# A change to a kernel

A Trainium2 kernel in raw Bass. Each change is traced through the code before it is run; then its result is given, and at the end why.

## The kernel

This version passes the check below. Parts that the changes do not touch are left out, as marked.

~~~python
from contextlib import ExitStack
import concourse.bass as bass
from concourse import mybir
ALU = mybir.AluOpType
ACT = mybir.ActivationFunctionType
AX = mybir.AxisListType
F32 = mybir.dt.float32
F32R = mybir.dt.float32r
F16 = mybir.dt.float16
BF16 = mybir.dt.bfloat16
I32 = mybir.dt.int32
U32 = mybir.dt.uint32
P = 128
EPS = 1e-5
TOP_K = 2
MASKED = -1e30
LOWEST = -3e38
def xattn_moe_kernel(nc, x, ctx_tokens, mask, router_t, weights, out):
    B, S, D = x.shape
    E = router_t.shape[2]
    KD = D // P
    F = 192
    FB = F - P
    T = B * S
    NBLK = (TOP_K * T + E * (P - 1)) // P
    NA = TOP_K * B
    WGU = KD * 2 * F
    WA0 = E * WGU
    WCH = (WA0 + E * D) // B
    WBCH = E * D // B
    WHALF = WCH // 2
    SCALE = float(D) ** -0.5
    VALUES = 5
    assert S == P and FB == P // 2 and E * B == P and WCH + WBCH == weights.shape[2]
    xn2_rows = nc.dram_tensor("xn2_rows", (T + P, D), F32).ap()
    with ExitStack() as ctx:
        def sem(name):
            return ctx.enter_context(nc.semaphore(name))
        def sb(name, shape, dt, scope=ctx):
            return scope.enter_context(nc.sbuf_tensor(name, shape, dt))
        def ps(name, shape, dt, scope=ctx):
            return scope.enter_context(nc.psum_tensor(name, shape, dt))
        w_hi = sb("w_hi", [P, WA0 + E * D], F32R)
        w_lo = sb("w_lo", [P, WA0 + E * D], F32R)
        w_rest = sb("w_rest", [P, E * D], F32R)
        x1 = sb("x1", [P, B, D], F32)
        ident = sb("ident", [P, P], F32)
        row_iota = sb("row_iota", [P, P], BF16)
        blk_iota = sb("blk_iota", [P, NBLK], BF16)
        batch_off = sb("batch_off", [P, TOP_K, B], BF16)
        row_id = sb("row_id", [P, 1], F32)
        pad_token = sb("pad_token", [P, 1], F32)
        expert_iota = sb("expert_iota", [P, B, E], F32)
        before_expert = sb("before_expert", [P, E, E], F32)
        before_token = sb("before_token", [P, P], F16)
        before_batch = sb("before_batch", [P, B, E], F16)
        same_expert = sb("same_expert", [P, E], F16)
# ... lines 58 to 61 left out
        valid = sb("valid", [P, B], F32)
        gate_slot = sb("gate_slot", [P, NBLK], F32)
        slot_token = sb("slot_token", [P, NBLK], U32)
        blk_expert = sb("blk_expert", [P, NBLK], I32)
        with ExitStack() as a:
            ctx_in = sb("ctx_in", [P, 4, D], F32, a)
# ... lines 68 to 72 left out
            bias_now = sb("bias_now", [P, 2, P], BF16, a)
            scores = sb("scores", [P, P], F32, a)
            probs = sb("probs", [P, P], F32, a)
            probs_t = sb("probs_t", [P, P], F32, a)
            xn2 = sb("xn2", [P, 2, D], F32, a)
            xn2_t = sb("xn2_t", [P, KD, P], F32, a)
            router_w = sb("router_w", [P, KD, E], F32, a)
            w_stage = sb("w_stage", [P, 2, WCH + WBCH], F32, a)
            bn_a = sb("bn_a", [P, 2, 6], F32, a)
# ... lines 82 to 88 left out
            top = sb("top", [P, 1], F32, a)
# ... lines 90 to 95 left out
            rs2 = sb("rs2", [P, B, E], F32, b)
            not_top = sb("not_top", [P, B, E], F32, b)
            cand = sb("cand", [P, B, E], F32, b)
            top1 = sb("top1", [P, B], F32, b)
            top2 = sb("top2", [P, B], F32, b)
            first1 = sb("first1", [P, B], F32, b)
            first2 = sb("first2", [P, B], F32, b)
            hot1 = sb("hot1", [P, B, E], F32, b)
            hot2 = sb("hot2", [P, B, E], F32, b)
# ... lines 105 to 117 left out
            slot_hl = sb("slot_hl", [P, 2, NA], F32, b)
            slot_blk = sb("slot_blk", [P, NA], BF16, b)
            row_diff = sb("row_diff", [P, NA], F32, b)
# ... lines 121 to 124 left out
            gate_part = sb("gate_part", [P, 3, NA], BF16, b)
# ... lines 126 to 128 left out
            hot_blk = sb("hot_blk", [P, NA, NBLK], BF16, b)
# ... lines 130 to 143 left out
            ps_c = ps("ps_c", [P, KD, P], F32, a)
# ... lines 145 to 148 left out
            ps_router = ps("ps_router", [P, B * E], F32, a)
# ... lines 150 to 159 left out
        const_made = sem("const_made")
# ... lines 161 to 205 left out
        routed = sem("routed")
        sort_step = sem("sort_step")
# ... lines 208 to 214 left out
        hot_val_done = sem("hot_val_done")
# ... lines 216 to 218 left out
        split_step = sem("split_step")
        rows_done = sem("rows_done")
        hot_row_done = sem("hot_row_done")
        hot_blk_done = sem("hot_blk_done")
# ... lines 223 to 243 left out
        def over_batches(eng, step, ahead, behind):
            rounds = (B - 4 - ahead) // 4
            for i in range(-ahead, 4):
                step(0, i)
            with eng.Fori(0, rounds) as r:
                for u in range(4, 8):
                    step(r, u)
            for i in range(4 + 4 * rounds, B + behind):
                step(0, i)
        def on(r, u, shift, n=B):
            return not isinstance(r, int) or 0 <= 4 * r + u + shift < n
        def over_blocks(eng, step, ahead, behind):
            rounds = (NBLK - 4 - ahead) // 2
            for i in range(-ahead, 4):
                step(0, i)
            with eng.Fori(0, rounds) as r:
                for u in range(4, 6):
                    step(r, u)
            for i in range(4 + 2 * rounds, NBLK + behind):
                step(0, i)
        def has(r, u, shift):
            return not isinstance(r, int) or 0 <= u + shift < NBLK
        def wait_alone(eng, signal, value):
            eng.wait_ge(signal, value)
            eng.sem_inc(waits_alone, 1)
        def hot_times(eng, k, value, n):
            return eng.tensor_tensor(hot_val[:, n, k, :], hot_blk[:, n, :],
                                     value.unsqueeze(2).to_broadcast([P, NA // 2, NBLK]), ALU.mult)
        @block.sync
        def _(sp):
            def batch(r, u):
# ... lines 275 to 283 left out
                if isinstance(r, int) and u == -3:
                    sp.dma_start(mask_words[:, :, :], mask.partition_broadcast(P)).then_inc(mask_loaded, 16)
                    sp.dma_start(router_w[:, :, :], router_t).then_inc(router_loaded, 16)
                if on(r, u, 2):
                    for half in range(2):
                        if on(r, u, 0):
                            sp.wait_ge(w_lo_done, 2 * i + half + 1)
                            if half:
                                sp.wait_ge(rest_lo_done, i + 1)
                        piece = (slice(0, WHALF), slice(WHALF, WCH + WBCH))[half]
                        sp.dma_start(w_stage[:, u % 2, piece],
                                     weights[i + 2, :, piece]).then_inc(w_loaded[half][u % 2], 16)
                if isinstance(r, int) and u == -1:
                    sp.wait_ge(zeros_made, 1)
# ... lines 298 to 308 left out
            sp.wait_ge(x1_stored, 16 * (B // 4))
            sp.wait_ge(scattered[0], 16 * ((NBLK + 1) // 2))
            sp.wait_ge(scattered[1], 16 * (NBLK // 2))
        @block.gpsimd
        def _(pool):
            g = nc.gpsimd
            g.memset(minus_half[:, :], -0.5)
            g.memset(eps_col[:, :], EPS).then_inc(const_made, 1)
            g.memset(ident[:, :], 0.0).then_inc(const_made, 1)
            pool.wait_ge(const_made, 2)
            g.affine_select(out=ident[:, :], in_=ident[:, :], compare_op=ALU.not_equal, fill=1.0, base=0,
                            pattern=[[-1, P]], channel_multiplier=1).then_inc(const_made, 1)
            g.memset(xn2[:, 1, :], 0.0).then_inc(zeros_made, 1)
            def batch(r, u):
                i = 4 * r + u
                if on(r, u, 2):
                    pool.wait_ge(mv1_done, i + 3)
                    g.tensor_tensor(var1[:, u % 2:u % 2 + 1], mv1[:, u % 2, 1:2], eps_col[:, :], ALU.add).then_inc(var1_done, 1)
                    pool.wait_ge(var1_done, i + 3)
                    if on(r, u, 1):
                        pool.wait_ge(xn_done, i + 2)
                    g.tensor_tensor(rstd1[:, :], var1[:, u % 2:u % 2 + 1], minus_half[:, :], ALU.pow).then_inc(rstd1_done, 1)
                if on(r, u, 0):
                    pool.wait_ge(w_hi_done, 2 * i + 1)
                    lower(i, u, 0).then_inc(w_lo_done, 1)
                if on(r, u, -2):
                    pool.wait_ge(mv2_done, i - 1)
                    g.tensor_tensor(var2[:, u % 2:u % 2 + 1], mv2[:, u % 2, 1:2], eps_col[:, :],
                                    ALU.add).then_inc(var2_done, 1)
                    pool.wait_ge(var2_done, i - 1)
                    if on(r, u, -3):
                        pool.wait_ge(xn2_done, i - 2)
                    g.tensor_tensor(rstd2[:, :], var2[:, u % 2:u % 2 + 1], minus_half[:, :], ALU.pow).then_inc(rstd2_done, 1)
                if on(r, u, 0):
                    pool.wait_ge(w_hi_done, 2 * i + 2)
                    lower(i, u, 1).then_inc(w_lo_done, 1)
            def lower(i, u, half):
                piece = bass.ds(i * WCH + half * WHALF, WHALF)
                return g.tensor_tensor(w_lo[:, piece], w_stage[:, u % 2, half * WHALF:(half + 1) * WHALF],
                                       w_hi[:, piece].bitcast(F32), ALU.subtract)
            def sort_constants():
                g.memset(ones16[:, :], 1.0).then_inc(const_made, 1)
                g.iota(row_iota[:, :], [[1, P]], base=0, channel_multiplier=0,
                       allow_small_or_imprecise_dtypes=True).then_inc(const_made, 1)
                g.iota(blk_iota[:, :], [[1, NBLK]], base=0, channel_multiplier=0,
                       allow_small_or_imprecise_dtypes=True).then_inc(const_made, 1)
                g.iota(batch_off[:, :, :], [[0, TOP_K], [P, B]], base=-T, channel_multiplier=0,
                       allow_small_or_imprecise_dtypes=True).then_inc(const_made, 1)
                g.iota(pad_token[:, :], [[0, 1]], base=T, channel_multiplier=1,
                       allow_small_or_imprecise_dtypes=True).then_inc(const_made, 1)
                g.iota(row_id[:, :], [[0, 1]], base=0, channel_multiplier=1,
                       allow_small_or_imprecise_dtypes=True).then_inc(const_made, 1)
                g.iota(expert_iota[:, :, :], [[0, B], [1, E]], base=0, channel_multiplier=0,
                       allow_small_or_imprecise_dtypes=True).then_inc(const_made, 1)
                g.memset(before_expert[:, :, :], 1.0).then_inc(const_made, 1)
                pool.wait_ge(const_made, 11)
                g.affine_select(out=before_expert[:, :, :], in_=before_expert[:, :, :], compare_op=ALU.is_gt,
                                fill=0.0, base=0, pattern=[[1, E], [-1, E]],
                                channel_multiplier=0).then_inc(const_made, 1)
                g.affine_select(out=before_token[:, :], in_=ones16[:, :], compare_op=ALU.is_gt,
                                fill=0.0, base=0, pattern=[[1, P]],
                                channel_multiplier=-1).then_inc(const_made, 1)
                pool.wait_ge(batch_made, 1)
                g.affine_select(out=before_batch[:, :, :], in_=before_batch[:, :, :], compare_op=ALU.is_gt,
                                fill=0.0, base=0, pattern=[[E, B], [0, E]],
                                channel_multiplier=-1).then_inc(batch_made, 1)
            sort_constants()
            over_batches(pool, batch, 2, 3)
            def then(ins):
                ins.then_inc(split_step, 1)
                split[0] += 1
                pool.wait_ge(split_step, split[0])
            split = [0]
            pool.wait_ge(gate_done, 1)
            then(g.tensor_copy(gate_part[:, 0, :], gate[:, :]))
            then(g.tensor_tensor(gate_rest[:, 0, :], gate[:, :], gate_part[:, 0, :], ALU.subtract))
            then(g.tensor_copy(gate_part[:, 1, :], gate_rest[:, 0, :]))
            then(g.tensor_tensor(gate_rest[:, 1, :], gate_rest[:, 0, :], gate_part[:, 1, :], ALU.subtract))
            then(g.tensor_copy(gate_part[:, 2, :], gate_rest[:, 1, :]))
            pool.wait_ge(hot_blk_done, 1)
            for half in range(2):
                n = slice(half * NA // 2, (half + 1) * NA // 2)
                for k in (3, 4):
                    hot = hot_times(g, k, gate_part[:, k - 2, n], n)
                hot.then_inc(hot_val_pool, 1)
            pool.wait_ge(slot_token_done, 1)
            pool.wait_ge(pads_stored, 32)
            pool.wait_ge(xn2_stored[0], 16 * (B // 2))
            pool.wait_ge(xn2_stored[1], 16 * (B // 2))
            def blocks(r, u):
                b = 2 * r + u
                if has(r, u, 3):
                    v = u + 3
                    if has(r, u, 1):
                        pool.wait_ge(gathered[v % 2], 16 * r + 16 * ((v - 2) // 2 + 1))
                        pool.wait_ge(g_turned, b + 2)
                    g.tensor_copy(idx[v % 2][:, :], slot_token[:, bass.ds(b + 3, 1)]).then_inc(idx_done, 1)
                    wait_alone(pool, idx_done, b + 4)
                    g.indirect_dma_start(out=xg[:, v % 2, :], out_offset=None, in_=xn2_rows[:, :],
                                         in_offset=bass.IndirectOffsetOnAxis(ap=idx[v % 2][:, 0:1], axis=0)
                                         ).then_inc(gathered[v % 2], 16)
                if has(r, u, -3):
                    v = u - 3
                    if has(r, u, -5):
                        pool.wait_ge(scattered[v % 2], 16 * r + 16 * ((v - 2) // 2 + 1))
                    g.tensor_copy(idx_out[v % 2][:, :], slot_token[:, bass.ds(b - 3, 1)]).then_inc(idx_out_done, 1)
                    pool.wait_ge(idx_out_done, b - 2)
                    pool.wait_ge(y_done, b - 2)
                    if has(r, u, -4):
                        wait_alone(pool, scattered[(v - 1) % 2], 16 * r + 16 * ((v - 1) // 2 + 1))
                    else:
                        wait_alone(pool, x1_stored, 16 * (B // 4))
                    g.indirect_dma_start(out=out[:, :],
                                         out_offset=bass.IndirectOffsetOnAxis(ap=idx_out[v % 2][:, 0:1], axis=0),
                                         in_=y[:, v % 2, :], in_offset=None,
                                         compute_op=ALU.add).then_inc(scattered[v % 2], 16)
            over_blocks(pool, blocks, 3, 3)
        @block.tensor
        def _(pe):
            t = nc.tensor
            pe.wait_ge(const_made, 3)
            pe.wait_ge(router_loaded, 16)
            def batch(r, u):
# ... lines 432 to 434 left out
                    if on(r, u, -2):
                        pe.wait_ge(pt_ready, i - 1)
                    t.transpose(ps_p[:, 0:P], probs[:, :], ident[:, :]).then_inc(p_turned, 1)
                if on(r, u, 0):
                    pe.wait_ge(xt_ready, i + 1)
                    pe.wait_ge(ct_ready, i + 1)
                    if on(r, u, -1):
                        pe.wait_ge(top_done, i)
                    for k in range(KD):
                        mm = t.matmul(ps_s[:, 0:P], xn_t[:, k, :], ctx_t[:, k, :],
                                      start=(k == 0), stop=(k == KD - 1))
                    mm.then_inc(scored, 1)
                if on(r, u, 1):
                    v = u + 1
                    pe.wait_ge(ctx_loaded[v % 4], 16 * r + 16 * (v // 4 + 1))
                    for k in range(KD):
                        mm = t.transpose(ps_c[:, k, :], ctx_in[:, v % 4, k * P:(k + 1) * P], ident[:, :])
                    mm.then_inc(c_turned, 1)
                    pe.wait_ge(xn_done, i + 2)
                    for k in range(KD):
                        mm = t.transpose(ps_x[:, k, :], xn[:, k * P:(k + 1) * P], ident[:, :])
                    mm.then_inc(x_turned, 1)
                if on(r, u, -4):
                    pe.wait_ge(x2t_ready, i - 3)
                    for k in range(KD):
                        mm = t.matmul(ps_router[:, bass.ds((i - 4) * E, E)], xn2_t[:, k, :], router_w[:, k, :],
                                      start=(k == 0), stop=(k == KD - 1))
                    mm.then_inc(routed, 1)
                if on(r, u, -3):
                    pe.wait_ge(xn2_done, i - 2)
                    for k in range(KD):
                        mm = t.transpose(ps_x2[:, k, :], xn2[:, (u - 3) % 2, k * P:(k + 1) * P], ident[:, :])
                    mm.then_inc(x2_turned, 1)
                if on(r, u, -1):
                    pe.wait_ge(pt_ready, i)
                    if on(r, u, -3):
                        pe.wait_ge(x1_done, i - 2)
                    t.matmul(ps_r[:, (u - 1) % 2, :], probs_t[:, :], ctx_in[:, (u - 1) % 4, :],
                             start=True, stop=True).then_inc(read_out, 1)
            over_batches(pe, batch, 1, 4)
            pe.wait_ge(hot16_done, 1)
            t.matmul(ps_total[:, 0:1], hot16.rearrange("p b e -> p (b e)"), ones16[:, 0:1],
                     start=True, stop=True).then_inc(totaled, 1)
            pe.wait_ge(totals_done, 1)
            pe.wait_ge(batch_made, 2)
            t.matmul(ps_count[:, 0:E], totals[:, :], same_expert[:, :], start=True, stop=True).then_inc(ranked, 1)
            pe.wait_ge(const_made, 13)
            t.matmul(ps_rank[:, 0:P], before_token[:, :], hot16.rearrange("p b e -> p (b e)"),
                     start=True, stop=False)
            t.matmul(ps_rank[:, 0:P], totals[:, :], before_batch.rearrange("p b e -> p (b e)"),
                     start=False, stop=True).then_inc(ranked, 1)
            for n in range(NA):
                pe.wait_ge(hot_row_done, n + 1)
                pe.wait_ge(hot_val_act, n + 1)
                if n % (NA // 2) == 0:
                    pe.wait_ge(hot_val_done, n // (NA // 2) + 1)
                    pe.wait_ge(hot_val_pool, n // (NA // 2) + 1)
                mm = t.matmul(ps_inv[:, 0:VALUES * NBLK], hot_row[:, n, :],
                              hot_val[:, n, :, :].rearrange("p v b -> p (v b)"),
                              start=(n == 0), stop=(n == NA - 1))
            mm.then_inc(inverted, 1)
            pe.wait_ge(w_hi_done, 2 * B)
            pe.wait_ge(w_lo_done, 2 * B)
# ... lines 498 to 500 left out
            def expert_of(b):
                return pe.value_load(blk_expert[0:1, bass.ds(b, 1)], min_val=0, max_val=E - 1)
            def blocks(r, u):
                b = 2 * r + u
# ... lines 505 to 508 left out
                if has(r, u, 0):
# ... lines 510 to 518 left out
                    for k in range(KD):
                        mm = t.matmul(ps_gu[:, u % 2, 0:2 * F], xg_lo[:, u % 2, k, :],
                                      w_hi[:, bass.ds(e * WGU + k * 2 * F, 2 * F)],
                                      start=False, stop=(k == KD - 1))
                    mm.then_inc(gate_up, 1)
                if has(r, u, 2):
                    v = u + 2
# ... lines 526 to 529 left out
                    for k in range(KD):
                        mm = t.transpose(ps_xg[:, v % 2, k, :], xg[:, v % 2, k * P:(k + 1) * P], ident[:, :])
                    mm.then_inc(g_turned, 1)
                if has(r, u, -1):
                    v = u - 1
# ... lines 535 to 538 left out
                    for half in range(2):
                        mm = t.transpose(ps_h[:, v % 2, half * P:(half + 1) * P], hid[:, v % 2, half, :], ident[:, :])
                    mm.then_inc(h_turned, 1)
                if has(r, u, -2):
                    pe.wait_ge(h_hi, b - 1)
# ... lines 544 to 554 left out
                    for n, (lhs, w) in enumerate(products):
                        if n == 3:
                            pe.wait_ge(h_lo, b - 1)
                        mm = t.matmul(ps_y[:, u % 2, :], lhs, w, start=(n == 0), stop=(n == len(products) - 1))
                    mm.then_inc(down, 1)
            over_blocks(pe, blocks, 2, 2)
        @block.scalar
        def _(act):
            s = nc.scalar
            def batch(r, u):
                i = 4 * r + u
                if on(r, u, -1):
                    act.wait_ge(p_turned, i)
                    if on(r, u, -2):
                        act.wait_ge(read_out, i - 1)
                    s.activation(probs_t[:, :], ps_p[:, 0:P], ACT.Copy).then_inc(pt_ready, 1)
                if on(r, u, 0):
                    for half in range(2):
                        act.wait_ge(w_loaded[half][u % 2], 32 * r + 16 * (u // 2 + 1))
                        s.activation(w_hi[:, bass.ds(i * WCH + half * WHALF, WHALF)],
                                     w_stage[:, u % 2, half * WHALF:(half + 1) * WHALF],
                                     ACT.Copy).then_inc(w_hi_done, 1)
                    s.activation(w_rest[:, bass.ds(i * WBCH, WBCH)], w_stage[:, u % 2, WCH:WCH + WBCH],
                                 ACT.Copy).then_inc(rest_hi_done, 1)
                    act.wait_ge(neg_done, i + 1)
                    if on(r, u, -1):
                        act.wait_ge(p_turned, i)
                    s.activation(probs[:, :], scores[:, :], ACT.Exp, bias=neg_top[:, :],
                                 accum_out=psum_p[:, :]).then_inc(exp_done, 1)
                if on(r, u, 1):
                    act.wait_ge(c_turned, i + 2)
                    if on(r, u, 0):
                        act.wait_ge(scored, i + 1)
                    s.activation(ctx_t[:, :, :], ps_c[:, :, :], ACT.Copy).then_inc(ct_ready, 1)
                    act.wait_ge(x_turned, i + 2)
                    s.activation(xn_t[:, :, :], ps_x[:, :, :], ACT.Copy).then_inc(xt_ready, 1)
                    if isinstance(r, int) and u == -1:
                        act.wait_ge(bias_done, 1)
                    s.activation(bias_now[:, (u + 1) % 2, :], bias[:, bass.ds(i + 1, 1), :].rearrange("p o m -> p (o m)"),
                                 ACT.Copy).then_inc(bias_ready, 1)
                if on(r, u, -3):
                    act.wait_ge(x2_turned, i - 2)
                    if on(r, u, -4):
                        act.wait_ge(routed, i - 3)
                    s.activation(xn2_t[:, :, :], ps_x2[:, :, :], ACT.Copy).then_inc(x2t_ready, 1)
            over_batches(act, batch, 1, 3)
            act.wait_ge(gap_done, 1)
            s.activation(exp_d[:, :], gap[:, :], ACT.Exp).then_inc(exp_d_done, 1)
            act.wait_ge(const_made, 1)
            s.activation(silu_probe[:, :], eps_col[:, :], ACT.Silu)
            act.wait_ge(hot_blk_done, 1)
            act.wait_ge(rows_done, 1)
            for n in range(NA):
                s.activation(hot_val[:, n, 1, :], hot_blk[:, n, :], ACT.Copy,
                             scale=row_diff[:, n:n + 1]).then_inc(hot_val_act, 1)
            act.wait_ge(gate_slot_done, 1)
            def blocks(r, u):
                b = 2 * r + u
                if has(r, u, 0):
                    act.wait_ge(gate_up, b + 1)
                    if has(r, u, -2):
                        act.wait_ge(hid_done, b - 1)
                    s.activation(act_g[:, u % 2, :], ps_gu[:, u % 2, 0:F], ACT.Silu).then_inc(silu_done, 1)
                if has(r, u, 2):
                    v = u + 2
                    act.wait_ge(g_turned, b + 3)
                    if has(r, u, 0):
                        act.wait_ge(gate_up, b + 1)
                    s.activation(xg_hi[:, v % 2, :, :], ps_xg[:, v % 2, :, :], ACT.Copy).then_inc(g_hi, 1)
                if has(r, u, -1):
                    v = u - 1
                    act.wait_ge(h_turned, b)
                    if has(r, u, -3):
                        act.wait_ge(down, b - 2)
                    s.activation(hid_hi[:, v % 2, :, :], ps_h[:, v % 2, 0:2 * P],
                                 ACT.Copy).then_inc(h_hi, 1)
                if has(r, u, -2):
                    act.wait_ge(down, b - 1)
                    if has(r, u, -4):
                        act.wait_ge(scattered[u % 2], 16 * r + 16 * ((u - 4) // 2 + 1))
                    s.activation(y[:, u % 2, :], ps_y[:, u % 2, :], ACT.Copy,
                                 scale=gate_slot[:, bass.ds(b - 2, 1)]).then_inc(y_done, 1)
            over_blocks(act, blocks, 2, 2)
        @block.vector
        def _(dve):
            v_ = nc.vector
            dve.wait_ge(const_made, 3)
            with nc.allow_low_precision("zeros and ones"):
                v_.tensor_reduce(same_expert[:, :], ident.rearrange("p (b e) -> p e b", e=E), AX.X,
                                 ALU.add).then_inc(same_made, 1)
            dve.wait_ge(same_made, 1)
            v_.tensor_copy(before_batch[:, :, :],
                           same_expert[:, :].unsqueeze(1).to_broadcast([P, B, E])).then_inc(batch_made, 1)
            def add_readout(i, u):
                dve.wait_ge(factor_done, i - 1)
                dve.wait_ge(read_out, i - 1)
                v_.scalar_tensor_tensor(x1[:, i - 2, :], ps_r[:, u % 2, :], factor[:, u % 2, :],
                                        x1[:, i - 2, :], ALU.mult, ALU.add).then_inc(x1_done, 1)
            def batch(r, u):
                i = 4 * r + u
                last = isinstance(r, int) and u == B + 1
                if on(r, u, -2) and not last:
                    add_readout(i, u)
                if on(r, u, 0):
# ... lines 659 to 662 left out
                    v_.tensor_tensor_reduce(scores[:, :], ps_s[:, 0:P], bias_now[:, u % 2, :], SCALE, LOWEST,
                                            ALU.add, ALU.max, top[:, :]).then_inc(top_done, 1)
                if on(r, u, -2):
                    wait_alone(dve, x1_done, i - 1)
                    v_.bn_stats(bn_b[:, :], x1[:, i - 2, :]).then_inc(bn2_done, 1)
                if on(r, u, 0):
                    dve.wait_ge(top_done, i + 1)
                    v_.tensor_scalar(neg_top[:, :], top[:, :], -1.0, None, ALU.mult).then_inc(neg_done, 1)
                if on(r, u, 3):
                    v = u + 3
# ... lines 673 to 680 left out
                if on(r, u, 2):
# ... lines 682 to 684 left out
                    v_.tensor_scalar(xn[:, :], x1[:, i + 2, :], mv1[:, u % 2, 0:1], rstd1[:, :],
                                     ALU.subtract, ALU.mult).then_inc(xn_done, 1)
                if on(r, u, 0):
                    dve.wait_ge(exp_done, i + 1)
                    v_.reciprocal(inv_p[:, :], psum_p[:, :]).then_inc(inv_done, 1)
                    dve.wait_ge(rest_hi_done, i + 1)
                    v_.tensor_tensor(w_rest[FB:P, bass.ds(i * WBCH, WBCH)], w_stage[FB:P, u % 2, WCH:WCH + WBCH],
                                     w_rest[FB:P, bass.ds(i * WBCH, WBCH)].bitcast(F32),
                                     ALU.subtract).then_inc(rest_lo_done, 1)
                    dve.wait_ge(inv_done, i + 1)
                    v_.tensor_scalar(factor[:, u % 2, :], inv_p[:, :], valid[:, bass.ds(i, 1)], None,
                                     ALU.mult).then_inc(factor_done, 1)
                if isinstance(r, int) and u == -2:
                    dve.wait_ge(mask_loaded, 16)
                    v_.tensor_copy(bias[:, :, :], mask_u8).then_inc(mask_copied, 1)
                    v_.tensor_reduce(valid[:, :], mask_words[:, :, :], AX.X, ALU.max).then_inc(valid_done, 1)
                    dve.wait_ge(mask_copied, 1)
                    v_.tensor_scalar(bias[:, :, :], bias[:, :, :], -MASKED / SCALE,
                                     MASKED / SCALE, ALU.mult, ALU.add).then_inc(bias_done, 1)
                    dve.wait_ge(valid_done, 1)
                    v_.tensor_scalar(valid[:, :], valid[:, :], 1.0, None, ALU.min).then_inc(valid_done, 1)
                    dve.wait_ge(valid_done, 2)
                if isinstance(r, int) and u == B:
                    add_readout(i + 1, u + 1)
                if on(r, u, -2):
                    dve.wait_ge(rstd2_done, i - 1)
                    if isinstance(r, int) and u == 3:
                        dve.wait_ge(pads_stored, 32)
                    if on(r, u, -4):
                        dve.wait_ge(x2_turned, i - 3)
                        dve.wait_ge(xn2_stored[u % 2], 32 * r + 16 * ((u - 4) // 2 + 1))
                    v_.tensor_scalar(xn2[:, u % 2, :], x1[:, i - 2, :], mv2[:, u % 2, 0:1],
                                     rstd2[:, :], ALU.subtract, ALU.mult).then_inc(xn2_done, 1)
            over_batches(dve, batch, 3, 2)
            chain = [0]
            def then(ins):
                chain[0] += 1
                ins.then_inc(sort_step, 1)
                dve.wait_ge(sort_step, chain[0])
            def over_e(m):
                return m.unsqueeze(2).to_broadcast([P, B, E])
            dve.wait_ge(routed, B)
            dve.wait_ge(xn2_stored[0], 16 * (B // 2))
            dve.wait_ge(xn2_stored[1], 16 * (B // 2))
            dve.wait_ge(const_made, 13)
            dve.wait_ge(batch_made, 2)
            rs = ps_router.rearrange("p (b e) -> p b e", e=E)
            then(v_.tensor_reduce(top1[:, :], rs[:, :, :], AX.X, ALU.max))
            then(v_.tensor_tensor(not_top[:, :, :], rs[:, :, :], over_e(top1[:, :]), ALU.is_lt))
            then(v_.scalar_tensor_tensor(cand[:, :, :], not_top[:, :, :], float(E), expert_iota[:, :, :],
                                         ALU.mult, ALU.add))
            then(v_.tensor_reduce(first1[:, :], cand[:, :, :], AX.X, ALU.min))
            then(v_.tensor_tensor(hot1[:, :, :], expert_iota[:, :, :], over_e(first1[:, :]), ALU.is_equal))
            then(v_.scalar_tensor_tensor(rs2[:, :, :], hot1[:, :, :], LOWEST, rs[:, :, :], ALU.mult, ALU.add))
            then(v_.tensor_reduce(top2[:, :], rs2[:, :, :], AX.X, ALU.max))
            then(v_.tensor_tensor(not_top[:, :, :], rs2[:, :, :], over_e(top2[:, :]), ALU.is_lt))
            then(v_.scalar_tensor_tensor(cand[:, :, :], not_top[:, :, :], float(E), expert_iota[:, :, :],
                                         ALU.mult, ALU.add))
            then(v_.tensor_reduce(first2[:, :], cand[:, :, :], AX.X, ALU.min))
            then(v_.tensor_tensor(hot2[:, :, :], expert_iota[:, :, :], over_e(first2[:, :]), ALU.is_equal))
            v_.tensor_tensor(hot16[:, :, :], hot1[:, :, :], hot2[:, :, :], ALU.add).then_inc(hot16_done, 1)
            v_.tensor_tensor(gap[:, :], top2[:, :], top1[:, :], ALU.subtract).then_inc(gap_done, 1)
            dve.wait_ge(totaled, 1)
            v_.tensor_scalar(totals[:, :], ones16[:, :], ps_total[:, 0:1], None, ALU.mult).then_inc(totals_done, 1)
            dve.wait_ge(exp_d_done, 1)
            then(v_.tensor_scalar(denom[:, :], exp_d[:, :], 1.0, None, ALU.add))
            then(v_.reciprocal(gate[:, 0:B], denom[:, :]))
            v_.tensor_tensor(gate[:, B:NA], gate[:, 0:B], exp_d[:, :], ALU.mult).then_inc(gate_done, 1)
            dve.wait_ge(ranked, 1)
            then(v_.tensor_scalar(blocks_i[:, 0, :], ps_count[:, 0:E], float(P - 1), None, ALU.add))
            then(v_.tensor_scalar(blocks_i[:, 1, :], blocks_i[:, 0, :], 7, None, ALU.logical_shift_right))
            then(v_.tensor_copy(blocks_f[:, :], blocks_i[:, 1, :]))
            then(v_.tensor_tensor(start_terms[:, :, :], before_expert[:, :, :],
                                  blocks_f[:, :].unsqueeze(1).to_broadcast([P, E, E]), ALU.mult))
            then(v_.tensor_reduce(start[:, :], start_terms[:, :, :], AX.X, ALU.add))
            dve.wait_ge(ranked, 2)
            then(v_.scalar_tensor_tensor(slot[:, :, :], start[:, :].unsqueeze(1).to_broadcast([P, B, E]), float(P),
                                         ps_rank[:, 0:P].rearrange("p (b e) -> p b e", e=E),
                                         ALU.mult, ALU.add))
            v_.tensor_tensor(picked[:, 0, :, :], hot1[:, :, :], slot[:, :, :], ALU.mult)
            then(v_.tensor_tensor(picked[:, 1, :, :], hot2[:, :, :], slot[:, :, :], ALU.mult))
            then(v_.tensor_reduce(slot_f[:, :], picked.rearrange("p k b e -> p (k b) e"), AX.X, ALU.add))
            then(v_.tensor_copy(slot_i[:, 0, :], slot_f[:, :]))
            v_.tensor_scalar(slot_i[:, 1, :], slot_i[:, 0, :], 7, None, ALU.logical_shift_right)
            then(v_.tensor_scalar(slot_i[:, 2, :], slot_i[:, 0, :], P - 1, None, ALU.bitwise_and))
            v_.tensor_copy(slot_blk[:, :], slot_i[:, 1, :])
            v_.tensor_copy(slot_hl[:, :, :], slot_i[:, 1:3, :]).then_inc(slot_hl_done, 1)
            dve.wait_ge(slot_hl_done, 1)
            v_.tensor_tensor(hot_blk[:, :, :], blk_iota[:, :].unsqueeze(1).to_broadcast([P, NA, NBLK]),
                             slot_blk[:, :].unsqueeze(2).to_broadcast([P, NA, NBLK]),
                             ALU.is_equal).then_inc(hot_blk_done, 1)
            v_.tensor_scalar(row_diff[:, :], slot_hl[:, 1, :], -1.0, row_id[:, :],
                             ALU.mult, ALU.add).then_inc(rows_done, 1)
            dve.wait_ge(hot_blk_done, 1)
            dve.wait_ge(split_step, 1)
            for half in range(2):
                n = slice(half * NA // 2, (half + 1) * NA // 2)
                batches = batch_off.rearrange("p k b -> p (k b)")[:, n]
                hot_times(v_, 0, batches, n)
                hot = hot_times(v_, 2, gate_part[:, 0, n], n)
                hot.then_inc(hot_val_done, 1)
                for row in range(n.start, n.stop):
                    v_.tensor_scalar(hot_row[:, row, :], row_iota[:, :], slot_hl[:, 1, row:row + 1], None,
                                     ALU.is_equal).then_inc(hot_row_done, 1)
            then(v_.tensor_tensor(begun[:, :, :], blk_iota[:, :].unsqueeze(2).to_broadcast([P, NBLK, E - 1]),
                                  start[:, 1:E].unsqueeze(1).to_broadcast([P, NBLK, E - 1]), ALU.is_ge))
            then(v_.tensor_reduce(blk_f[:, :], begun[:, :, :], AX.X, ALU.add))
            v_.tensor_copy(blk_expert[:, :], blk_f[:, :]).then_inc(blk_done, 1)
            dve.wait_ge(inverted, 1)
            def part(k):
                return ps_inv[:, k * NBLK:(k + 1) * NBLK]
            then(v_.tensor_scalar(row_off[:, :], part(1), pad_token[:, :], None, ALU.add))
            v_.tensor_tensor(slot_token[:, :], part(0), row_off[:, :], ALU.add).then_inc(slot_token_done, 1)
            then(v_.tensor_copy(gate_low[:, :], part(4)))
            then(v_.tensor_tensor(gate_low[:, :], part(3), gate_low[:, :], ALU.add))
            v_.tensor_tensor(gate_slot[:, :], part(2), gate_low[:, :], ALU.add).then_inc(gate_slot_done, 1)
            def blocks(r, u):
                b = 2 * r + u
                if has(r, u, 0):
                    dve.wait_ge(silu_done, b + 1)
                    if has(r, u, -2):
                        dve.wait_ge(h_turned, b - 1)
                    v_.tensor_tensor(hid[:, u % 2, 0, :], act_g[:, u % 2, 0:P], ps_gu[:, u % 2, F:F + P],
                                     ALU.mult)
                    v_.tensor_tensor(hid[:, u % 2, 1, :].rearrange("p (h f) -> p h f", h=2),
                                     act_g[:, u % 2, P:F].unsqueeze(1).to_broadcast([P, 2, FB]),
                                     ps_gu[:, u % 2, F + P:2 * F].unsqueeze(1).to_broadcast([P, 2, FB]),
                                     ALU.mult).then_inc(hid_done, 1)
                if has(r, u, 2):
                    v = u + 2
# ... lines 815 to 824 left out
def kernel(x, ctx_2048, mask_BxS2_bk0, L0_ffn_w_gate_router, L0_ffn_w_gate_proj, L0_ffn_w_up_proj,
# ... lines 826 to 830 left out
    P = 128
# ... lines 832 to 834 left out
    B, S, D = x.shape
    E, F, _ = gate.shape
    KD = D // P
# ... lines 838 to 840 left out
    first = dn[:, :P].transpose(1, 0, 2).reshape(P, -1)
# ... lines 842 to 854 left out
    args = [nc.dram_tensor(k, v.shape, mb.dt.from_np(v.dtype), kind="ExternalInput").ap()
            for k, v in arrays.items()]
    out = nc.dram_tensor("out", (B * S + P, D), mb.dt.float32, kind="ExternalOutput").ap()
# ... lines 858 to 861 left out
~~~

## The check

Each version is built for the chip and then run in the instruction-level simulator with its race detector on. The run must end, and the outputs must be finite and agree with the reference within bounds. A version can fail by a data race, a semaphore race, a deadlock, NaN or inf, wrong values, a read of memory that it has not written, or a refusal by the build. The simulator fills memory that was never written with NaN and refuses most reads of bytes that still belong to an earlier tile.

## Change 1, to the kernel above

~~~diff
--- before.py
+++ after.py
@@ -30,6 +30,7 @@
     WBCH = E * D // B
     WHALF = WCH // 2
     SCALE = float(D) ** -0.5
+    EARLY = 12
     VALUES = 5
     assert S == P and FB == P // 2 and E * B == P and WCH + WBCH == weights.shape[2]
     xn2_rows = nc.dram_tensor("xn2_rows", (T + P, D), F32).ap()
@@ -385,10 +386,10 @@
             then(g.tensor_copy(gate_part[:, 1, :], gate_rest[:, 0, :]))
             then(g.tensor_tensor(gate_rest[:, 1, :], gate_rest[:, 0, :], gate_part[:, 1, :], ALU.subtract))
             then(g.tensor_copy(gate_part[:, 2, :], gate_rest[:, 1, :]))
-            pool.wait_ge(hot_blk_done, 1)
             for half in range(2):
+                pool.wait_ge(hot_blk_done, half + 1)
                 n = slice(half * NA // 2, (half + 1) * NA // 2)
-                for k in (3, 4):
+                for k in (2, 3, 4):
                     hot = hot_times(g, k, gate_part[:, k - 2, n], n)
                 hot.then_inc(hot_val_pool, 1)
             pool.wait_ge(slot_token_done, 1)
@@ -602,9 +603,10 @@
             s.activation(exp_d[:, :], gap[:, :], ACT.Exp).then_inc(exp_d_done, 1)
             act.wait_ge(const_made, 1)
             s.activation(silu_probe[:, :], eps_col[:, :], ACT.Silu)
-            act.wait_ge(hot_blk_done, 1)
             act.wait_ge(rows_done, 1)
             for n in range(NA):
+                if n % (NA // 2) == 0:
+                    act.wait_ge(hot_blk_done, n // (NA // 2) + 1)
                 s.activation(hot_val[:, n, 1, :], hot_blk[:, n, :], ACT.Copy,
                              scale=row_diff[:, n:n + 1]).then_inc(hot_val_act, 1)
             act.wait_ge(gate_slot_done, 1)
@@ -721,27 +723,30 @@
                 chain[0] += 1
                 ins.then_inc(sort_step, 1)
                 dve.wait_ge(sort_step, chain[0])
-            def over_e(m):
-                return m.unsqueeze(2).to_broadcast([P, B, E])
+            scores_of = ps_router.rearrange("p (b e) -> p b e", e=E)
+            def choose(first, last):
+                n = slice(first, last)
+                def over_e(m):
+                    return m[:, n].unsqueeze(2).to_broadcast([P, last - first, E])
+                def best(scores, top, first_of, hot):
+                    then(v_.tensor_reduce(top[:, n], scores, AX.X, ALU.max))
+                    then(v_.tensor_tensor(not_top[:, n, :], scores, over_e(top), ALU.is_lt))
+                    then(v_.scalar_tensor_tensor(cand[:, n, :], not_top[:, n, :], float(E), expert_iota[:, n, :],
+                                                 ALU.mult, ALU.add))
+                    then(v_.tensor_reduce(first_of[:, n], cand[:, n, :], AX.X, ALU.min))
+                    then(v_.tensor_tensor(hot[:, n, :], expert_iota[:, n, :], over_e(first_of), ALU.is_equal))
+                best(scores_of[:, n, :], top1, first1, hot1)
+                then(v_.scalar_tensor_tensor(rs2[:, n, :], hot1[:, n, :], LOWEST, scores_of[:, n, :],
+                                             ALU.mult, ALU.add))
+                best(rs2[:, n, :], top2, first2, hot2)
+            dve.wait_ge(const_made, 13)
+            dve.wait_ge(routed, EARLY)
+            choose(0, EARLY)
             dve.wait_ge(routed, B)
+            choose(EARLY, B)
             dve.wait_ge(xn2_stored[0], 16 * (B // 2))
             dve.wait_ge(xn2_stored[1], 16 * (B // 2))
-            dve.wait_ge(const_made, 13)
             dve.wait_ge(batch_made, 2)
-            rs = ps_router.rearrange("p (b e) -> p b e", e=E)
-            then(v_.tensor_reduce(top1[:, :], rs[:, :, :], AX.X, ALU.max))
-            then(v_.tensor_tensor(not_top[:, :, :], rs[:, :, :], over_e(top1[:, :]), ALU.is_lt))
-            then(v_.scalar_tensor_tensor(cand[:, :, :], not_top[:, :, :], float(E), expert_iota[:, :, :],
-                                         ALU.mult, ALU.add))
-            then(v_.tensor_reduce(first1[:, :], cand[:, :, :], AX.X, ALU.min))
-            then(v_.tensor_tensor(hot1[:, :, :], expert_iota[:, :, :], over_e(first1[:, :]), ALU.is_equal))
-            then(v_.scalar_tensor_tensor(rs2[:, :, :], hot1[:, :, :], LOWEST, rs[:, :, :], ALU.mult, ALU.add))
-            then(v_.tensor_reduce(top2[:, :], rs2[:, :, :], AX.X, ALU.max))
-            then(v_.tensor_tensor(not_top[:, :, :], rs2[:, :, :], over_e(top2[:, :]), ALU.is_lt))
-            then(v_.scalar_tensor_tensor(cand[:, :, :], not_top[:, :, :], float(E), expert_iota[:, :, :],
-                                         ALU.mult, ALU.add))
-            then(v_.tensor_reduce(first2[:, :], cand[:, :, :], AX.X, ALU.min))
-            then(v_.tensor_tensor(hot2[:, :, :], expert_iota[:, :, :], over_e(first2[:, :]), ALU.is_equal))
             v_.tensor_tensor(hot16[:, :, :], hot1[:, :, :], hot2[:, :, :], ALU.add).then_inc(hot16_done, 1)
             v_.tensor_tensor(gap[:, :], top2[:, :], top1[:, :], ALU.subtract).then_inc(gap_done, 1)
             dve.wait_ge(totaled, 1)
@@ -770,19 +775,17 @@
             v_.tensor_copy(slot_blk[:, :], slot_i[:, 1, :])
             v_.tensor_copy(slot_hl[:, :, :], slot_i[:, 1:3, :]).then_inc(slot_hl_done, 1)
             dve.wait_ge(slot_hl_done, 1)
-            v_.tensor_tensor(hot_blk[:, :, :], blk_iota[:, :].unsqueeze(1).to_broadcast([P, NA, NBLK]),
-                             slot_blk[:, :].unsqueeze(2).to_broadcast([P, NA, NBLK]),
-                             ALU.is_equal).then_inc(hot_blk_done, 1)
-            v_.tensor_scalar(row_diff[:, :], slot_hl[:, 1, :], -1.0, row_id[:, :],
-                             ALU.mult, ALU.add).then_inc(rows_done, 1)
-            dve.wait_ge(hot_blk_done, 1)
-            dve.wait_ge(split_step, 1)
-            for half in range(2):
-                n = slice(half * NA // 2, (half + 1) * NA // 2)
-                batches = batch_off.rearrange("p k b -> p (k b)")[:, n]
-                hot_times(v_, 0, batches, n)
-                hot = hot_times(v_, 2, gate_part[:, 0, n], n)
-                hot.then_inc(hot_val_done, 1)
+            halves = [slice(half * NA // 2, (half + 1) * NA // 2) for half in range(2)]
+            for n in halves:
+                v_.tensor_tensor(hot_blk[:, n, :], blk_iota[:, :].unsqueeze(1).to_broadcast([P, NA // 2, NBLK]),
+                                 slot_blk[:, n].unsqueeze(2).to_broadcast([P, NA // 2, NBLK]),
+                                 ALU.is_equal).then_inc(hot_blk_done, 1)
+                if n.start == 0:
+                    v_.tensor_scalar(row_diff[:, :], slot_hl[:, 1, :], -1.0, row_id[:, :],
+                                     ALU.mult, ALU.add).then_inc(rows_done, 1)
+            for half, n in enumerate(halves):
+                dve.wait_ge(hot_blk_done, half + 1)
+                hot_times(v_, 0, batch_off.rearrange("p k b -> p (k b)")[:, n], n).then_inc(hot_val_done, 1)
                 for row in range(n.start, n.stop):
                     v_.tensor_scalar(hot_row[:, row, :], row_iota[:, :], slot_hl[:, 1, row:row + 1], None,
                                      ALU.is_equal).then_inc(hot_row_done, 1)
~~~

### Trace

1. The diff, in order.
- A constant `EARLY = 12` is added.
- Pool: the wait on `hot_blk_done` becomes one per half (`half + 1`), and k runs over (2, 3, 4), so Pool also writes `hot_val[:, n, 2, :]` from `gate_part[:, 0, n]`.
- Scalar: the `hot_blk_done` wait moves into the n loop, at n = 0 and n = NA // 2.
- Vector: the top-2 choice is split into `choose(0, EARLY)` after `routed >= EARLY` and `choose(EARLY, B)` after `routed >= B`. It touches `ps_router`, `top1`, `top2`, `not_top`, `cand`, `first1`, `first2`, `hot1`, `hot2`, `rs2`. The `xn2_stored` waits now follow both calls. `const_made >= 13` now precedes them.
- Vector: `hot_blk` is made in two halves with two increments. `row_diff` sits between them. The k = 2 product and the `split_step` wait leave Vector, and `hot_val_done` moves to the k = 0 product.

2. Sizes. The printed asserts give E * B = 128. The value of B is not printed. B = 16 and E = 8 fit `EARLY = 12` and the unrolled trips, and are used below. Then NA = 32 and T = 2048, and NBLK = (4096 + 8 * 127) // 128 = 39. `ps_router` is [P, 128] F32, 512 bytes per partition, which fits one 2 KiB bank. No allocation changes, so no space sum is needed.

3. Do the half counts of `hot_blk_done` hold? Vector increments once per slice: 1 after entries 0..15, 2 after 16..31. Pool at half 0 waits for 1 and reads `hot_blk[:, 0:16, :]`; at half 1 it waits for 2. Scalar at n = 0 waits for 1 and at n = 16 for 2. Vector waits `half + 1` before its own `hot_times`. Each read is covered. All increments come from one in-order queue, so the value 1 can only mean the first half.

4. Is the k = 2 part of `hot_val` complete before PE reads it? Pool's last product in a half is k = 4, and it carries `hot_val_pool`. PE waits `hot_val_pool >= 1` at n = 0 and 2 at n = 16. The k = 2, 3, 4 instructions are on one Pool queue over the same partitions. Each core does its own share in order, and the Trainium skill (GPSIMD Engine Reference) says completion needs all eight cores, so the k = 4 completion covers k = 2. The operand `gate_part[:, 0, n]` was written through `then` with `split_step` waited on. Operands are SBUF BF16, legal for Pool. Vector no longer reads `gate_part`, so its `split_step >= 1` wait is no longer needed there.

5. `hot_val_done` is incremented once per half by the k = 0 product, and PE waits for 1 and 2. `hot_val_act` still rises 32 times. `hot_row_done` rises 32 times. `row_diff` depends on `slot_hl` and `row_id`; Scalar waits `rows_done >= 1` before n = 0. The wait counts agree.

6. Does `choose` compute the same values? For n = 0:12, `over_e(top)` has shape [P, 12, 8], matching `scores_of[:, n, :]`; for n = 12:16 it is [P, 4, 8]. The sequence max, is_lt, candidate index, min, is_equal is the old one, each step waited on through `sort_step`. `rs2[:, n, :]` comes from `hot1` and the scores, as before. `chain[0]` counts 22 instead of 11 by itself. At most one tensor input is in PSUM per instruction: `not_top` reads PSUM scores and the SBUF `top`; `rs2` reads SBUF `hot1` and PSUM. These are legal. `hot16` reads all 16 batches after both calls, and the last `then` has waited.

7. `const_made >= 13` is met by 3 + 8 + 2 Pool increments, all before Pool's batch loop. `expert_iota` is therefore written. No cycle appears: Vector has finished `over_batches` and the missing routings need only PE and Scalar, neither of which waits for the sort before `over_batches` ends.

8. Is scratch memory an issue? `rs2` through `hot2` are in scope `b`, `ctx_in` and `xn2` in scope `a`. The line that opens `b` is left out, as are lines 90 to 95, so whether they alias cannot be fixed. If `b` reuses the base of `a` and begins near `rs2`, the choice buffers take 6 * 512 + 4 * 64 = 3328 bytes. `ctx_in` is 4 * D * 4 bytes, 4096 at D = 256 and 8192 at D = 512. The last PE read of `ctx_in` carries `read_out`, and `add_readout` waited for 16. Those bytes would then be free. With other tensors first in `b`, the buffers could reach `xn2` before the moved `xn2_stored` waits, or `xn2_t` and `router_w` before `routed >= B`. This remains open but unproved.

9. What does PE do while Vector runs `choose(0, EARLY)`? The Vector batch loop ends at u = B + 1 = 17 with `xn2` of batch 15, `xn2_done` = 16. PE takes that in its trip u = 18 (`pe.wait_ge(xn2_done, i - 2)`, 16), transposes into `ps_x2`, then waits in trip 19 for `x2t_ready` = 16 from Scalar. Only then does it issue
`t.matmul(ps_router[:, bass.ds((i - 4) * E, E)], ...)` for i - 4 = 15, columns 120..127. Batch 15's router matmul thus always comes after Vector's last batch instruction. Batches 12..14 may come earlier or not; `routed >= 12` only proves batches 0..11.

10. Vector meanwhile passes `dve.wait_ge(routed, EARLY)` and reads `scores_of[:, 0:12, :]`, columns 0..95, in the max, the is_lt and the `rs2` instructions. Do the bytes overlap? No: PE writes columns 96..127. Is there any order between them? Batch 15's matmul waits for `x2t_ready`, which does not depend on the choice. Vector does not wait for it until `dve.wait_ge(routed, B)`, after the first call. Nothing orders the two.

11. Does disjointness by column suffice? The Trainium skill's PSUM page says it does not: a TensorE write and a VectorE read in one bank and one 32-partition quadrant collide even at disjoint columns, and the guard must go by bank. Both accesses cover all 128 partitions and `ps_router` is one bank. The old code waited `routed >= B` before its first read, which excluded this.

12. Could timing keep them apart? After `xn2_done` = 16, PE needs KD transposes, a Scalar copy and KD matmuls, while Vector issues the reads at positions 1, 2 and 6 of its chain, each followed by a semaphore wait. These spans are of similar size, so the third read can fall on the matmuls. Only a checker that compares bytes would find the pair harmless.

13. Weighing. Halving of `hot_blk`, the move of the k = 2 product, shapes and counts all close. Two places stay: possible aliasing in step 8, unproved, and the same-bank read of `ps_router` during PE writes, which no semaphore orders on any schedule. The latter is met first. The forecast is a PSUM bank conflict between `choose(0, EARLY)` and the last router matmuls, with doubt over whether the check works by bank or by bytes.

Verdict before the run: it fails with a data race (chance of passing: 42 in 100).

### Result

The version failed with a data race.

~~~text
PsumBankConflict: PSUM bank conflict (core 0): DVE READ(ps_router) and the earlier PE WRITE(ps_router) both use PSUM bank 7, partitions 0-31, and nothing orders them: the earlier instruction is PE instruction #344 and engine DVE is only synchronized with PE instructions through #332.
Prior Instruction I-1300 :  PE Matmult out=[dt.float32@ps_router_set+112:[[128, 128], [1, 8]]] in=[dt.float32@router_w_set+24:[[32, 128], [1, 8]], dt.float32@xn2_t_set+384:[[512, 128], [1, 128]]] start_tensor_calc=False stop_tensor_calc=True tile_size=(128, 128) tile_position=(0, 0)  update:S[routed]++1
Current Instruction I-3463 : DVE TensorReduce wait:S[routed]>=12 out=[dt.float32@top1_set:[[16, 128], [1, 12]]] in=[dt.float32@ps_router_set:[[128, 128], [8, 12], [1, 8]]] op=AluOpType.max axis=AxisListType.X  update:S[sort_step]++1
~~~

## Trying a fix

Steps 9 to 11 found this. PE #344 (I-1300) writes columns 112..119, batch 14; DVE I-3463 reads 0..95 after `routed>=12`, synchronized only through #332. Both touch bank 7. Batches 12 to 15 need another bank; `ps_c` is idle, and stalling PE before batch 12 would deadlock.

~~~diff
--- before.py
+++ after.py
@@ -458,6 +458,10 @@
                 if on(r, u, -4):
                     pe.wait_ge(x2t_ready, i - 3)
+                    if isinstance(r, int) and u - 4 >= EARLY:
+                        routing = ps_c[:, 0, (u - 4 - EARLY) * E:(u - 3 - EARLY) * E]
+                    else:
+                        routing = ps_router[:, bass.ds((i - 4) * E, E)]
                     for k in range(KD):
-                        mm = t.matmul(ps_router[:, bass.ds((i - 4) * E, E)], xn2_t[:, k, :], router_w[:, k, :],
+                        mm = t.matmul(routing, xn2_t[:, k, :], router_w[:, k, :],
                                       start=(k == 0), stop=(k == KD - 1))
                     mm.then_inc(routed, 1)
@@ -724,6 +728,7 @@
                 ins.then_inc(sort_step, 1)
                 dve.wait_ge(sort_step, chain[0])
-            scores_of = ps_router.rearrange("p (b e) -> p b e", e=E)
-            def choose(first, last):
+            early_scores = ps_router[:, 0:EARLY * E].rearrange("p (b e) -> p b e", e=E)
+            late_scores = ps_c[:, 0, 0:(B - EARLY) * E].rearrange("p (b e) -> p b e", e=E)
+            def choose(first, last, routed_scores):
                 n = slice(first, last)
                 def over_e(m):
@@ -736,13 +741,13 @@
                     then(v_.tensor_reduce(first_of[:, n], cand[:, n, :], AX.X, ALU.min))
                     then(v_.tensor_tensor(hot[:, n, :], expert_iota[:, n, :], over_e(first_of), ALU.is_equal))
-                best(scores_of[:, n, :], top1, first1, hot1)
-                then(v_.scalar_tensor_tensor(rs2[:, n, :], hot1[:, n, :], LOWEST, scores_of[:, n, :],
+                best(routed_scores, top1, first1, hot1)
+                then(v_.scalar_tensor_tensor(rs2[:, n, :], hot1[:, n, :], LOWEST, routed_scores,
                                              ALU.mult, ALU.add))
                 best(rs2[:, n, :], top2, first2, hot2)
             dve.wait_ge(const_made, 13)
             dve.wait_ge(routed, EARLY)
-            choose(0, EARLY)
+            choose(0, EARLY, early_scores)
             dve.wait_ge(routed, B)
-            choose(EARLY, B)
+            choose(EARLY, B, late_scores)
             dve.wait_ge(xn2_stored[0], 16 * (B // 2))
             dve.wait_ge(xn2_stored[1], 16 * (B // 2))
~~~

PE waits `ct_ready >= 16` in trip 15, so Scalar has read `ps_c` for the last time before trips 16 to 19 write it. Vector reads those scores only after `routed >= B`, and PE starts later products after `hot16_done`. No space or semaphore is added. The message's strides give B = 16, E = 8, KD = 4, so `ps_c` likely fills its own bank. The early scratch writes of step 8 stay the main doubt. Chance of passing: 83 in 100.

The patched version passed the check.

The run confirms that with batches 12 to 15 in `ps_c` no bank conflict is left; it was in the simulator, and the patched version was not run on a chip. The patch cures the fault and gives up no part of the change or its overlap. "Batches 12 to 15 need another bank" is too wide: batch 12 was already ordered by `read_out`, so only 13 to 15 were open. That `ps_c` fills a bank alone rests on left-out allocations.

## Why change 1 failed

PSUM is guarded by bank and quadrant, as the message and the Trainium skill's PSUM page have it: disjoint columns do not separate two engines. Before change 1, `dve.wait_ge(routed, B)` stood ahead of the first read of `ps_router` and protected these lines.

On a chip an actual overlap raises `PSUM_COLLISION` and can return wrong data; how often it would overlap was not run.

The trace in hindsight. The forecast was right. Steps 9 to 11 decided it: `routed >= 12` leaves later router matmuls unordered, and the guard must go by bank.

Step 8 is false: "6 * 512 + 4 * 64 = 3328 bytes". The printed choice buffers are five of [P, B, E] (`rs2`, `not_top`, `cand`, `hot1`, `hot2`) and four of [P, B], so 5 * 512 + 4 * 64 = 2816.

Step 9 is false in "Batches 12..14 may come earlier or not": batch 12 is ordered, since PE issues it before the `read_out` = 16 matmul that Vector awaits; only 13 to 15 are open.

Step 12's timing was a guess; the first read already met the conflict. Step 8's aliasing rested on left-out lines; the patched version keeps that order, and it passed the simulator. The result settles the doubt whether the check works by bank.

To carry over. When a consumer of a PSUM tensor is started before its producer on another engine has finished, check that every write which that start does not wait for is ordered before or after the early reads, or goes to another bank or another quadrant; disjoint columns of one bank and quadrant do not separate two engines.
